# A change to a kernel

A Trainium2 kernel in raw Bass. Each change is traced through the code before it is run; then its result is given, and at the end why.

## The inputs

From the reference program:

~~~python
kernel_name = 'mk_adaln_d1_jaxref_r4_7e2388'
~~~

The reference program's inputs, by name, type and shape:

~~~text
L0_attn_query: float32 [4, 2048, 256]
L0_attn_Wq: float32 [256, 256]
L0_attn_Wk: float32 [256, 256]
L0_attn_Wv: float32 [256, 256]
L0_attn_Wo: float32 [256, 256]
L0_attn_lambda_q1: float32 [8]
L0_attn_lambda_k1: float32 [8]
L0_attn_lambda_q2: float32 [8]
L0_attn_lambda_k2: float32 [8]
L0_attn_subln_w: float32 [16]
L0_ffn_weight: float32 [256, 256]
L0_c: float32 [4, 256]
L0_wmod: float32 [256, 1536]
~~~

## The kernel

This version passes the check below. Parts that the changes do not touch are left out, as marked.

~~~python
from contextlib import ExitStack
import numpy as np
import concourse.bass as bass
from concourse import mybir
ALU = mybir.AluOpType
ACT = mybir.ActivationFunctionType
AX = mybir.AxisListType
F32 = mybir.dt.float32
BF16 = mybir.dt.bfloat16
P = 128
POLY = [0.7355579137802124, 2.0393989086151123, 2.827145576477051, 2.613037347793579, 1.8219317197799683]
LEAD = 1.3595123291015625
# ... lines 13 to 16 left out
ONE_PAIR = float(np.array([0x3F803F80], np.uint32).view(np.float32)[0])
# ... lines 18 to 21 left out
    def __init__(self, eng, sem, start, passed=None):
        self.eng, self.sem, self.start, self.count, self.passed = eng, sem, start, 0, passed
# ... lines 24 to 29 left out
def adaln_diff_attention(nc, x, wqT, wkT, wvT, woT, lq1, lk1, lq2, lk2, subln, wfT, cT, wmod, out):
    B, T, E = x.shape
    HD = lq1.shape[0]
    VD = 2 * HD
    NH = E // VD
    NS = 2 * NH
    NG = NS // 4
    CH = 512
    NC = T // CH
    NB = T // P
    BPC = CH // P
    EC = E // P
    PAIRS = 2
    SLOTS = 3
    PRING = 4
    LAG = 3
    VW = 32
    PARTS = 3
    UNITS = NC * NB
    BODY = 2 * UNITS
    SEGS = 2 * NC
    GP = NG // 2
    assert GP == NC
    QK_ROWS = [(0, 0), (0, 1), (0, 2), (1, 0), (1, 1), (2, 0)]
    ROWS = len(QK_ROWS)
    ROW_RUNS = [(0, 3), (3, 2), (5, 1)]
    KQ = HD * ROWS
    KS_ROWS = KQ + PARTS
    FIRST_TILES = (2, 3, 0, 1)
    BOX = NC + 1
# ... lines 60 to 65 left out
    A_STEPS, E_STEPS = 8, 6
    PIECES = 4
    HALF = NB // 2
    M_BLOCKS = 3
    M_BOUNDS = -(-NB // M_BLOCKS)
    FIRST_BANKS = (0, 1, 4, 5, 2, 3, 4)
    M_STEPS = M_BOUNDS + NC + 1
    CRIT = M_BOUNDS
    LAST = B * GP - 1
    def close(first):
        return [first + p for p in range(PIECES)]
    def part(p):
        return [p // 2 * NB + u for u in ((9, 10, 12, 13) if p % 2 else (0, 1, 2, 4))]
# ... lines 79 to 87 stand in the diff
        b, gp = body // GP, body % GP
        turn = gp == GP - 1 and b < B - 1
        at = {}
        def put(kind, job, tables):
            for i, units in enumerate(tables):
                for p, u in enumerate(units):
                    assert u not in at, (body, kind, i, u)
                    at[u] = (kind, job, i, p)
        if b < B - 1:
            put("a", body + NC, A_TURN if turn else [part(i + (body == 0)) for i in range(A_STEPS)])
            if b > 0:
                put("e", body - GP, E_TURN if turn else outputs(A_STEPS))
# ... lines 100 to 108 stand in the diff
                at[u] = ("m", b + 1, i, PIECES - 1)
        return at
    S_LINKS, E_LINKS, P_LINKS = 7, 6, 4
    D_UNIT, D_BEHIND, D_LINKS = 6, 14, 6
    ALL_SEGS = B * GP * SEGS
# ... lines 114 to 120 stand in the diff
    def shared_block(n):
        return n >= 0 and shared_unit(n // PAIRS) and n % PAIRS == 0
    def shares_below(n):
        if n <= 0:
            return 0
        k, at = divmod(n, PAIRS * NB)
        return SHARES[k] + (shared(k) and at > PAIRS * D_UNIT)
    def exps_below(n):
        return n - shares_below(n)
    RING = [u for u in range(ALL_SEGS * NB) if not shared_unit(u)]
    RING_AT = {u: r for r, u in enumerate(RING)}
# ... lines 132 to 134 left out
            units.insert(units.index(D_BEHIND) + 1, D_UNIT)
        return units
    def body_sums(body):
# ... lines 138 to 150 stand in the diff
    ROW_LOADS = 2 * 2
    EXACT_LOADS = (NG + 1) * ROW_LOADS + NC + 2
    A_STORES = 4 * len(ROW_RUNS) + 1
    DMA = 16
    q_scr = nc.dram_tensor("q_scr", [B, E, ROWS, T], BF16, kind="Internal").ap()
    k_scr = nc.dram_tensor("k_scr", [B, E, ROWS, T], BF16, kind="Internal").ap()
    v_scr = nc.dram_tensor("v_scr", [B, NG, P, NB, 2 * VW], F32, kind="Internal").ap()
    m_scr = nc.dram_tensor("m_scr", [B, NS, PARTS, T], BF16, kind="Internal").ap()
    attn_scr = nc.dram_tensor("attn_scr", [B, E, T], F32, kind="Internal").ap()
    mod_scr = nc.dram_tensor("mod_scr", [B, 2, E], F32, kind="Internal").ap()
    with ExitStack() as ctx:
        def sb(name, shape, dt=F32):
            return ctx.enter_context(nc.sbuf_tensor(name, shape, dt))
        def sem(name):
            return ctx.enter_context(nc.semaphore(name))
# ... lines 166 to 169 left out
        wq, wk, wv, wo, wf = (sb(f"w_{n}", [P, EC, E]) for n in ("q", "k", "v", "o", "f"))
        wmod_sb = sb("wmod_sb", [P, EC, 6 * E])
# ... lines 172 to 175 left out
        gates = sb("gates", [P, 4, E])
# ... lines 177 to 180 left out
        w_low = sb("w_low", [P, EC, E])
# ... lines 182 to 188 left out
        keys = [sb(f"keys{i}", [P, PAIRS, T], BF16) for i in range(2)]
        queries = [sb(f"queries{i}", [P, PAIRS, T], BF16) for i in range(2)]
        values = [sb(f"values{i}", [P, NB, 2, VW]) for i in range(2)]
# ... lines 192 to 203 left out
        seg_a = sb("seg_a", [32, CH // 32, 2 * VD])
        seg_o = sb("seg_o", [32, CH])
        d_y = sb("d_y", [P, 2 * CH])
        d_n = gates[:, :, :].rearrange("p k e -> p (k e)")
        d_probs = wmod_sb[:, :, :].rearrange("p c f -> p (c f)")[:, T // 2:T // 2 + PAIRS * 2 * CH].rearrange("p (r h c) -> p r h c", r=PAIRS, h=2)
        a_x = sb("a_x", [P, BPC, E])
# ... lines 210 to 213 left out
        normed = sb("normed", [P, BPC, E])
        a_hT = sb("a_hT", [P, EC, CH])
        a_qk = sb("a_qk", [P, 4, CH])
# ... lines 217 to 220 left out
        q_sign = sb("q_sign", [P, EC, 2, T], BF16)
        a_parts = sb("a_parts", [P, 4, PARTS, CH], BF16)
        a_v = sb("a_v", [P, NG, BPC, 2, VW])
        e_attn = sb("e_attn", [P, EC, CH])
        e_x = sb("e_x", [P, BPC, E])
        e_gate = sb("e_gate", [P, 2, E])
        e_open_t = sb("e_open_t", [P, 1])
        e_tmp = sb("e_tmp", [P, 2, E])
        e_x2 = sb("e_x2", [P, BPC, E])
# ... lines 230 to 232 left out
        e_y = sb("e_y", [P, BPC, E])
# ... lines 234 to 239 left out
        m_worst = sb("m_worst", [1, 1])
        m_flag = sb("m_flag", [1, 1], mybir.dt.int32)
        m_cols = sb("m_cols", [P, NB, NS])
# ... lines 243 to 248 stand in the diff
        p_parts = (a_parts, probs[:, 0:2, :, :, :].rearrange("p u r h c -> p (u r h c)").bitcast(BF16)[:, 0:4 * PARTS * CH].rearrange("p (i k t) -> p i k t", i=4, k=PARTS))
# ... lines 250 to 262 stand in the diff
        wmod_rest_loaded = sem("wmod_rest_loaded")
        small_loaded = sem("small_loaded")
        qkv_loaded = sem("qkv_loaded")
# ... lines 266 to 307 left out
        e_loaded = sem("e_loaded")
        e_mod_loaded = sem("e_mod_loaded")
        e_product = sem("e_product")
# ... lines 311 to 314 left out
        e_chain = sem("e_chain")
# ... lines 316 to 321 left out
        m_evacuated = sem("m_evacuated")
# ... lines 323 to 326 left out
        exact_split = sem("exact_split")
        exact_product = sem("exact_product")
        exact_evacuated = sem("exact_evacuated")
# ... lines 330 to 336 stand in the diff
        pv_read = sem("pv_read")
        s_chain = sem("s_chain")
        s_chain_n = sem("s_chain_n")
        seg_ms_done = sem("seg_ms_done")
        seg_rs_done = sem("seg_rs_done")
        seg_done = sem("seg_done")
        seg_stored = sem("seg_stored")
# ... lines 344 to 348 left out
        def _(sp):
            def a_load(b, tc):
                sp.dma_start(a_x[:, :, :], x[bass.ds(b, 1), bass.ds(tc * CH, CH), :].rearrange("o (n p) e -> p (o n) e", p=P)).then_inc(a_loaded, DMA)
            def p_load(tc):
                sp.dma_start(p_x[tc % 2][:, :, :], x[0:1, tc * CH:(tc + 1) * CH, :].rearrange("o (n p) e -> p (o n) e", p=P)).then_inc(p_x_loaded[tc % 2], DMA)
            def store_qk(parts, b, tc, i, stored):
                c = i % 2
                for first, n in ROW_RUNS:
                    part = QK_ROWS[first]
                    if i < 2:
                        src = parts[:, i, part[0]:part[0] + 1, :].broadcast_to([P, n, CH])
                    else:
                        src = parts[:, i, 0:n, :]
                    sp.dma_start((q_scr, k_scr)[i // 2][bass.ds(b, 1), c * P:(c + 1) * P, first:first + n, bass.ds(tc * CH, CH)].rearrange("o p r t -> p (o r) t"),
                                 src).then_inc(stored, DMA)
            def store_v(b, tc, stored):
                sp.dma_start(v_scr[bass.ds(b, 1), :, :, bass.ds(tc * BPC, BPC), :].rearrange("o g p n w -> p (o g) (n w)"),
                             a_v[:, :, :, :, :].rearrange("p g n h w -> p g (n h w)")).then_inc(stored, DMA)
            def a_store_qk(job, b, tc, i):
                sp.wait_ge(a_split, (job + 1) * 4 + i + 1)
                store_qk(a_parts, b, tc, i, a_stored)
# ... lines 370 to 372 left out
            def a_wait(jobs):
                sp.wait_ge(a_stored, (jobs + 1) * A_STORES * DMA)
            def e_loads(b, tc):
# ... lines 376 to 381 stand in the diff
            def e_store(b, tc, evacuated):
                sp.wait_ge(e_evacuated, evacuated)
                sp.dma_start(out[bass.ds(b, 1), bass.ds(tc * CH, CH), :].rearrange("o (n p) e -> p (o n) e", p=P), e_y[:, :, :]).then_inc(e_stored, DMA)
            def rows_of(b, g, buf, loaded, t=slice(0, T)):
                for half in range(2):
                    for tile, scr in ((queries[buf], q_scr), (keys[buf], k_scr)):
                        src = scr[bass.ds(b, 1), bass.ds(g * 4 * HD + half * 2 * HD, 2 * HD), :, t]
                        sp.dma_start(tile[64 * half:64 * half + KQ, :, t], src.rearrange("o (s d) r t -> (d r) (o s) t", d=HD)).then_inc(loaded, DMA)
            def first_rows(tc):
                sp.wait_ge(p_stored[tc % 2], (tc // 2 + 1) * (4 * len(ROW_RUNS) * DMA))
                sp.wait_ge(p_v_stored, (tc + 1) * DMA)
                rows_of(0, 0, 0, p_rows_loaded[tc], slice(tc * CH, (tc + 1) * CH))
                sp.dma_start(values[0][:, tc * BPC:(tc + 1) * BPC, :, :].rearrange("p n h w -> p n (h w)"),
                             v_scr[0:1, 0:1, :, tc * BPC:(tc + 1) * BPC, :].rearrange("o u p n w -> p (o u n) w")).then_inc(p_rows_loaded[tc], DMA)
            def group_rows(b, g, buf):
                rows_of(b, g, buf, group_loaded[buf])
                src = v_scr[bass.ds(b, 1), bass.ds(g, 1), :, :, :]
                sp.dma_start(values[buf][:, :, :, :].rearrange("p n h w -> p n (h w)"),
                             src.rearrange("o u p n w -> p (o u n) w")).then_inc(group_loaded[buf], DMA)
            def maxima_rows(b, g, buf, loaded):
                for half in range(2):
                    at = 64 * half + KQ
                    src = m_scr[bass.ds(b, 1), bass.ds(g * 4 + half * 2, 2), :, :]
                    sp.dma_start(queries[buf][at:at + PARTS, :, :], src.rearrange("o s i t -> (o i) s t")).then_inc(loaded, DMA)
            def group_maxima(b, g, buf):
                maxima_rows(b, g, buf, group_loaded[buf])
            def first_maxima(loaded, t=slice(0, T)):
                for half in range(2):
                    at = 64 * half + KQ
                    for s in range(PAIRS):
                        head = half * 2 + s
                        sp.dma_start(queries[0][at:at + PARTS, s, t], m_parts[head * PARTS:(head + 1) * PARTS, t]).then_inc(loaded, DMA)
            def m_store(b, stored):
                for k in range(NC):
                    at = slice(k * CH, (k + 1) * CH)
                    sp.dma_start(m_scr[bass.ds(b, 1), :, :, at].rearrange("o h i t -> (o h i) t"), m_parts[:, at]).then_inc(stored, DMA)
            sp.dma_start(c_sb[:, :, :], cT.rearrange("(c p) b -> p c b", p=P)).then_inc(c_loaded, DMA)
            p_load(0)
            sp.dma_start(wmod_sb[:, :, 0:2 * E], wmod[:, 0:2 * E].rearrange("(c p) f -> p c f", p=P)).then_inc(wmod_loaded, DMA)
            p_load(1)
            sp.dma_start(wmod_sb[:, :, 2 * E:6 * E], wmod[:, 2 * E:6 * E].rearrange("(c p) f -> p c f", p=P)).then_inc(wmod_rest_loaded, DMA)
# ... lines 423 to 457 left out
            for b in range(B):
                sp.wait_ge(m_flag_set, b + 1)
                exact = sp.value_load(m_flag[0:1, 0:1], min_val=0, max_val=1)
                with sp.If(exact > 0):
                    runs = sp.snap(exact_runs, min_val=0, max_val=B - 1)
                    if b > 0:
                        sp.wait_ge(group_loaded[0], loads_of(0, b * GP) * DMA)
# ... lines 465 to 468 left out
                    with sp.Fori(0, NG) as g:
                        rows_of(b, g, 0, m_rows_loaded)
                        wait_alone(sp, m_scores, (runs * NG + g + 1) * (4 * NB), sp_passed)
# ... lines 472 to 478 left out
                for gp in range(GP):
                    body = b * GP + gp
                    turn = gp == GP - 1 and b < B - 1
                    if 0 < b < B - 1:
                        if gp == 0:
                            e_modulation(b - 1)
                        e_loads(b - 1, gp)
                    elif b == B - 1 and gp < 2:
                        if gp == 0:
                            e_modulation(b - 1)
                        e_loads(b - 1, 2 * gp)
                    elif b == B - 1 and gp == 2:
                        e_modulation(b)
                    if gp == 0:
                        group_rows(b, gp * 2 + 1, 1)
                        group_maxima(b, gp * 2 + 1, 1)
                    for s in range(SEGS):
                        if b < B - 1:
# ... lines 497 to 500 left out
                            if s == 5 and body + 1 < (B - 1) * GP:
                                a_load((body + 1) // GP + 1, (body + 1) % GP)
                            if s == 6 and turn:
                                sp.wait_ge(m_evacuated, (b + 2) * M_STEPS)
                                first_maxima(group_loaded[0])
                                m_store(b + 1, m_stored)
                                sp.wait_ge(m_stored, (b + 2) * (NC * DMA))
                            if s == 7 and b > 0:
                                e_store(b - 1, gp, (body - GP + 1) * E_STEPS)
                        elif gp < 2:
                            if s == 3:
                                e_loads(b - 1, 2 * gp + 1)
# ... lines 513 to 534 stand in the diff
                            if turn:
# ... lines 536 to 543 stand in the diff
        @block.gpsimd
        def _(pool):
            def clear(tile, word):
                nc.gpsimd.memset(tile[:, :, :].rearrange("p s t -> p (s t)").bitcast(F32), word).then_inc(consts_set, 1)
            nc.gpsimd.memset(neg_half[:, :], -0.5).then_inc(consts_set, 1)
            clear(keys[0], ONE_PAIR)
# ... lines 550 to 566 left out
            def a_split_parts(job, i):
                src = a_qk[:, i, :]
# ... lines 569 to 572 left out
                link.then(nc.gpsimd.tensor_copy(a_parts[:, i, 0, :], src))
                link.then(nc.gpsimd.tensor_tensor(a_rest[:, :], src, a_parts[:, i, 0, :], ALU.subtract))
                link.then(nc.gpsimd.tensor_copy(a_parts[:, i, 1, :], a_rest[:, :]))
                nc.gpsimd.tensor_tensor(a_parts[:, i, 2, :], a_rest[:, :], a_parts[:, i, 1, :], ALU.subtract).then_inc(a_split, 1)
                pool.wait_ge(a_split, (job + 1) * 4 + i + 1)
            def e_power(job):
                pool.wait_ge(e_var, job + 1)
                nc.gpsimd.tensor_tensor(e_rstd[:, :], e_ve[:, :], neg_half[:, 0:BPC], ALU.pow).then_inc(e_rstd_done, 1)
            a_power(0)
            pool.wait_ge(a_normed, 1)
            nc.gpsimd.memset(a_v[:, :, :, :, :], 0.0).then_inc(consts_set, 1)
            pool.wait_ge(consts_set, 3)
            nc.gpsimd.memset(a_v[:, :, :, :, VD:VD + 1], 1.0).then_inc(consts_set, 1)
            nc.gpsimd.memset(ones[:, :], 1.0).then_inc(consts_set, 1)
            a_power(1)
            clear(keys[1], ONE_PAIR)
            def rest(tc, p):
# ... lines 590 to 593 left out
                nc.gpsimd.tensor_tensor(p_rest[p % 2], a_qk[:, i, :], p_parts[tc % 2][:, i, 0, :], ALU.subtract).then_inc(p_rest_done, 1)
# ... lines 595 to 610 left out
            for body in range(B * GP):
                b, gp = body // GP, body % GP
                for s in range(SEGS):
                    if b < B - 1:
                        if s in SPLITS and shared(body * SEGS + s):
                            pool.wait_ge(d_done, SHARES[body * SEGS + s] + 1)
                        for i in SPLITS.get(s, ()):
                            a_split_parts(body + NC, i)
                        if s == SEGS - 1 and body + 1 < (B - 1) * GP:
                            a_power(body + 1 + NC)
                        if b > 0 and s == 4:
# ... lines 622 to 629 stand in the diff
        @block.scalar
        def _(act):
            for w, src in ((wq, wqT), (wk, wkT), (wv, wvT)):
# ... lines 633 to 635 left out
            def turned(tc):
                if tc == 0:
                    act.wait_ge(cols_done, 1)
                for i in range(EC):
                    act.wait_ge(p_turned, tc * EC + i + 1)
                    nc.scalar.activation(p_hT[tc % 2][:, i, :], ps[:, i, :], ACT.Identity, bias=cols_sb[:, 0, i, 0:1], scale=cols_sb[:, 1, i, 0:1]).then_inc(p_turned_read, 1)
            def projected(tc, p):
# ... lines 643 to 647 left out
                if i < 2:
                    nc.scalar.activation(a_qk[:, i, :], ps[:, 2 + i, :], ACT.Copy, scale=SCALING).then_inc(p_projected_read, 1)
                else:
                    nc.scalar.activation(a_qk[:, i, :], ps[:, 2 + i, :], ACT.Copy, accum_out=a_sum[:, i - 2, tc:tc + 1]).then_inc(p_projected_read, 1)
# ... lines 652 to 654 left out
                nc.scalar.activation(p_parts[tc % 2][:, i, 0, :], a_qk[:, i, :], ACT.Copy).then_inc(p_head, 1)
# ... lines 656 to 681 left out
            for k in range(NC):
                act.wait_ge(m_product, CRIT + 1 + k + 1)
                nc.scalar.activation(m_parts[:, k * CH:(k + 1) * CH], ps[0:PARTS * NS, k, :], ACT.Copy).then_inc(p_maxima, 1)
            act.wait_ge(p_stored[1], 2 * (4 * len(ROW_RUNS) * DMA))
            for body in range(B * GP):
                for n in range(2 * BODY):
# ... lines 688 to 696 left out
                    nc.scalar.activation(probs_of(unit)[:, n % PAIRS, :, :], slots[slot_of(body, n)], ACT.Exp).then_inc(exp_done, 1)
        @block.tensor
        def _(pe):
            def columns(kinds, bank):
                for n, kind in enumerate(kinds):
                    for i in range(EC):
                        for c in range(EC):
                            last = nc.tensor.matmul(bank[:, (n * EC + i) * B:(n * EC + i + 1) * B], wmod_sb[:, c, kind * E + i * P:kind * E + (i + 1) * P], silu[:, c, :],
# ... lines 705 to 708 left out
            columns((0, 1), ps[:, 7, :]).then_inc(cols_product, 1)
# ... lines 710 to 714 left out
            def token_product(hT, w, n, c, bank):
                for j in range(0, P, 32):
                    last = nc.tensor.matmul(bank[j:j + 32, (n % 2) * E:(n % 2 + 1) * E], hT[:, c, n * P + j:n * P + j + 32], w[:, c, :],
                                            start=(c == 0), stop=(c == EC - 1))
                return last
            def feature_product(w, f, hT, half, c, bank):
                t = slice(half * (CH // 2), (half + 1) * (CH // 2))
# ... lines 722 to 730 left out
            def e_piece(i, p, bank):
                if i < 2:
                    return token_product(e_attn, wo, i * 2 + p // 2, p % 2, bank)
                if i < 4:
# ... lines 735 to 752 stand in the diff
                    last = nc.tensor.matmul(bank[0:PARTS * NS, n * P:(n + 1) * P], m_split[:, k * BPC + n, :, :].rearrange("p s i -> p (s i)"), ident_bf[:, :],
                                            start=True, stop=True)
                return last
            def m_step(m, i, bank=aux):
                if i == 0:
                    pe.wait_ge(m_open, m + 1)
                if i < M_BOUNDS:
                    for blk in range(M_BLOCKS * i, min(M_BLOCKS * (i + 1), NB)):
                        for c in range(EC):
                            at = (blk % M_BLOCKS) * (NS * BOX) + c * (NS // EC) * BOX
                            for sign in range(2):
                                last = nc.tensor.matmul(bank[:, at:at + (NS // EC) * BOX], q_sign[:, c, sign, blk * P:(blk + 1) * P],
                                                        box_w[:, c, sign, :, :].rearrange("p h k -> p (h k)"), start=(sign == 0), stop=(sign == 1))
                elif i == CRIT:
# ... lines 767 to 772 left out
            def scores(body, u, n):
                (buf, tc), blk = place_of(body, u // NB), u % NB
                before = body * (2 * BODY) + n - SLOTS
                if shared_block(before):
                    pe.wait_ge(d_read, shares_below(before) + 1)
                else:
                    pe.wait_ge(exp_done, SLOTS + exps_below(before + 1))
                for half in range(2):
                    at = 64 * half
                    last = nc.tensor.matmul(slots[slot_of(body, n)][:, half, :], keys[buf][at:at + KS_ROWS, n % PAIRS, blk * P:(blk + 1) * P],
                                            queries[buf][at:at + KS_ROWS, n % PAIRS, tc * CH:(tc + 1) * CH], start=True, stop=True)
                last.then_inc(scores_ready, 1)
            def weighted(body, u):
                seg, blk = u // NB, u % NB
                buf = place_of(body, seg)[0]
                if blk == 0:
                    pe.wait_ge(pv_read, body * SEGS + seg + 1)
                unit = body * BODY + u
                pe.wait_ge(exp_done, SLOTS + exps_below(PAIRS * (unit + 1)))
# ... lines 792 to 799 left out
            def turn(tc):
# ... lines 801 to 809 left out
            for tc in range(NC):
                pe.wait_ge(p_turned_read, (tc + 1) * EC)
                for j, i in enumerate(FIRST_TILES):
                    if tc > 0:
                        pe.wait_ge(p_projected_read, (tc - 1) * 4 + j + 1)
                    for p in range(PIECES):
                        last = a_piece(2 + i, p, ps[:, 2 + i, :], p_hT[tc % 2])
                    last.then_inc(p_projected, 1)
                if tc < NC - 1:
                    turn(tc + 1)
                for j in range(2):
                    if tc > 0:
                        pe.wait_ge(p_valued_read, (tc - 1) * 2 + j + 1)
                    for p in range(PIECES):
                        last = a_piece(6 + j, p, ps[:, 6 + j, :], p_hT[tc % 2])
                    last.then_inc(p_valued, 1)
            for i in range(M_BOUNDS):
                if i == NC:
                    pe.wait_ge(p_bounded, NC * 4)
                m_step(0, i, ps[:, FIRST_BANKS[i], :])
# ... lines 830 to 834 left out
            columns((3, 4), ps[:, 6, :])
            nc.tensor.matmul(ps[:, 6, 2 * EC * B:2 * EC * B + 1], ones[:, :], w_sum[:, :], start=True, stop=True)
            def gate_rows(n, kind):
                for c in range(EC):
                    last = nc.tensor.matmul(ps[0:B, 7, n * E:(n + 1) * E], silu[:, c, :], wmod_sb[:, c, kind * E:(kind + 1) * E], start=(c == 0), stop=(c == EC - 1))
                return last
            m_step(0, CRIT, ps[:, FIRST_BANKS[CRIT], :])
            gate_rows(0, 2)
            for k in range(NC):
                m_step(0, CRIT + 1 + k, ps[:, k, :])
            gate_rows(1, 5).then_inc(late_product, 1)
            pe.wait_ge(p_maxima, NC)
            pe.wait_ge(cols_done, 2)
            pe.wait_ge(setup_done, 1)
            pe.wait_ge(out_loaded, 2 * DMA)
# ... lines 850 to 855 stand in the diff
                pe.reg_mov(behind, 1)
                pe.br_lt(exact, 1, on_true=f"pe_ready_{b}", on_false=f"pe_exact_{b}").branch_hint(skip_hint)
                with nc.body(f"pe_exact_{b}", valid_engines=[pe.engine]):
                    if b > 0:
                        for u in body_sums(b * GP - 1)[BODY - LAG:]:
                            weighted(b * GP - 1, u)
                    pe.reg_mov(behind, 0)
                    runs = pe.snap(exact_runs, min_val=0, max_val=B - 1)
                    pe.wait_ge(m_evacuated, (b + 1) * M_STEPS)
                    pe.wait_ge(pv_read, b * (GP * SEGS) + 1)
                    with pe.Fori(0, NG) as g:
                        pe.wait_ge(m_rows_loaded, (runs * EXACT_LOADS + (g + 1) * ROW_LOADS) * DMA)
                        for n in range(4 * NB):
                            head, blk = n // NB, n % NB
                            pair, at = head // 2, 64 * (head % 2)
                            pe.wait_ge(m_reduced, (runs * NG + g) * (4 * NB) + n + 1)
                            for k in range(NC):
                                last = nc.tensor.matmul(ps[:, 4 * (n % 2) + k, :], queries[0][at:at + KQ, pair, blk * P:(blk + 1) * P],
                                                        keys[0][at:at + KQ, pair, k * CH:(k + 1) * CH], start=True, stop=True)
                            last.then_inc(m_scores, 1)
                    wait_alone(pe, m_reduced, (runs + 1) * NG * (4 * NB) + 2, pe_passed)
                    wait_alone(pe, exact_split, runs + 1, pe_passed)
                    for k in range(NC):
                        if k > 0:
                            pe.wait_ge(exact_evacuated, runs * NC + k)
                        m_transposes(k, aux).then_inc(exact_product, 1)
                    wait_alone(pe, exact_evacuated, (runs + 1) * NC, pe_passed)
                    wait_alone(pe, m_rows_loaded, (runs + 1) * (EXACT_LOADS * DMA), pe_passed)
                    pe.reg_add(exact_runs, exact_runs, 1)
                    pe.br(f"pe_ready_{b}")
# ... lines 886 to 892 stand in the diff
                            pe.wait_ge(p_rows_loaded[u // BPC], CHUNK_LOADS * DMA)
                        if body == 0 and u < UNITS and u % NB == 0:
                            pe.wait_ge(p_maxima_loaded[u // NB], 4 * DMA)
                        elif u % NB == 0 and place_of(body, u // NB)[1] == 0:
                            pe.wait_ge(group_loaded[place_of(body, u // NB)[0]], loads_of(place_of(body, u // NB)[0], body) * DMA)
                        if u == BODY - HALF and gp == GP - 1 and b < B - 1:
                            skip_hint = pe.mark_branch_hint_location()
                        for n in (PAIRS * u, PAIRS * u + 1):
# ... lines 901 to 903 left out
                        elif gp > 0:
                            weighted(body - 1, sums_before[u - LAG])
                        elif b > 0:
                            with pe.If(pe.snap(behind, min_val=0, max_val=1) > 0):
                                weighted(body - 1, sums_before[u - LAG])
                        if u not in steps:
                            continue
                        kind, job, i, p = steps[u]
                        if before and (kind == "m" or p == 0):
                            bkind, bjob, bi = before
                            if bkind == "a":
                                pe.wait_ge(a_evacuated, (bjob - NC) * A_STEPS + bi + 1)
                            elif bkind == "e":
                                pe.wait_ge(e_evacuated, bjob * E_STEPS + bi + 1)
                            else:
                                pe.wait_ge(m_evacuated, bjob * M_STEPS + bi + 1)
                        before = (kind, job, i)
                        if kind == "m":
                            m_step(job, i)
                        elif kind == "a":
                            if i == 0 and p == 0:
                                pe.wait_ge(a_normed, job + 1)
                            elif i == 2 and p == 0:
                                pe.wait_ge(a_evacuated, (job - NC) * A_STEPS + 2)
                            last = a_piece(i, p, aux)
                            if p == PIECES - 1:
                                last.then_inc(a_product, 1)
                        else:
                            if i == 0 and p == 0:
                                pe.wait_ge(e_evacuated, job * E_STEPS)
                                pe.wait_ge(e_loaded, (job + 1) * 3 * DMA)
                            elif i == 2 and p == 0:
                                pe.wait_ge(e_normed, job + 1)
                            elif i == 4 and p == 0:
                                pe.wait_ge(e_evacuated, job * E_STEPS + 4)
# ... lines 939 to 946 left out
        def _(dve):
# ... lines 948 to 974 left out
            V.memset(e_open_t[:, :], 0.0).then_inc(pv_read, 1)
# ... lines 976 to 991 left out
            def bounds(i, tc):
                src, at, c = a_qk[:, i, :], slice(tc, tc + 1), i % 2
# ... lines 994 to 1023 left out
            def e_evacuate(job, i, bank=aux):
                if i == 0:
                    dve.wait_ge(e_loaded, (job + 1) * 3 * DMA)
                    dve.wait_ge(e_mod_loaded, (job // NC + 1) * 2 * DMA)
                if i == 4:
                    dve.wait_ge(e_stored, (job + 1) * DMA)
                link = Chain(dve, e_chain, job * E_LINKS + (0, 1, 4, 4, 4, 5)[i])
                dve.wait_ge(e_product, job * E_STEPS + i + 1)
                b, two = job // NC, bank.rearrange("p (n e) -> p n e", n=2)
                n0 = (i % 2) * 2
                if i in (2, 3):
                    V.tensor_scalar(e_hT[:, i - 2, :], bank, cols_sb[:, 3, i - 2, b:b + 1], cols_sb[:, 2, i - 2, b:b + 1], ALU.mult, ALU.add).then_inc(e_evacuated, 1)
                    return
                gate, base, dst = (0, e_x, e_x2) if i < 2 else (1, e_x2, e_y)
                link.then(V.tensor_tensor(e_tmp[:, :, :], two, e_gate[:, gate:gate + 1, :].broadcast_to([P, 2, E]), ALU.mult))
                V.tensor_tensor(dst[:, n0:n0 + 2, :], e_tmp[:, :, :], base[:, n0:n0 + 2, :], ALU.add).then_inc(e_evacuated, 1)
                dve.wait_ge(e_evacuated, job * E_STEPS + i + 1)
# ... lines 1041 to 1068 left out
            def segment_sums(body, s):
                link = Chain(dve, s_chain, (body * SEGS + s) * S_LINKS)
                if body or s:
                    dve.wait_ge(seg_stored, (body * SEGS + s) * DMA)
                dve.wait_ge(pv_done, PRING + body * BODY + (s + 1) * NB)
                V.transpose(seg_t[:, :, :].rearrange("p c d -> p (c d)"), pv).then_inc(pv_read, 1)
                dve.wait_ge(pv_read, body * SEGS + s + 2)
                link.then(V.reciprocal(seg_r[:, :], seg_t[:, :, VD]))
                link.then(V.tensor_scalar(seg_rc[:, :], seg_r[:, :], coef[:, 0:1], None, ALU.mult))
                link.then(V.tensor_tensor(seg_w[:, :, :], seg_t[:, :, 0:VD], seg_rc[:, :].rearrange("p (c o) -> p c o", o=1).broadcast_to([P, NQ, VD]), ALU.mult))
                link.then(V.tensor_copy(seg_w2[:, :, :], seg_w[64:128, :, :]))
                link.then(V.tensor_tensor(seg_d[:, :, :], seg_w[0:64, :, :], seg_w2[:, :, :], ALU.add))
                link.then(V.tensor_tensor(seg_sq[:, :, :], seg_d[:, :, :], seg_d[:, :, :], ALU.mult))
                link.then(V.tensor_reduce(seg_ss[0:64, :], seg_sq[:, :, :], axis=AX.X, op=ALU.add))
                V.tensor_scalar(seg_ms[:, :], seg_ss[0:64, :], 1.0 / VD, EPS, ALU.mult, ALU.add).then_inc(seg_ms_done, 1)
            def segment_norms(body, s):
                dve.wait_ge(seg_rs_done, body * SEGS + s + 1)
                V.tensor_tensor(seg_n[:, :, :], seg_d[:, :, :], seg_rs[:, :].rearrange("p (c o) -> p c o", o=1).broadcast_to([64, NQ, VD]), ALU.mult).then_inc(s_chain_n, 1)
                dve.wait_ge(s_chain_n, (body * SEGS + s) * 2 + 1)
                for h in range(2):
                    q = slice(32 * h, 32 * h + 32)
                    last = V.scalar_tensor_tensor(seg_a[:, :, h * VD:(h + 1) * VD], seg_n[q, :, :], 1.0 - LAMBDA_INIT,
# ... lines 1091 to 1097 stand in the diff
                link.then(V.tensor_reduce(m_mean[:, :], a_sum[:, :, :], axis=AX.X, op=ALU.add))
                for sign in range(2):
                    last = V.tensor_scalar(box[:, :, sign, NC], m_mean[:, :], 1.0 / T, None, ALU.mult)
# ... lines 1101 to 1114 left out
            def m_evacuate(link, m, i, bank=aux):
                dve.wait_ge(m_product, m * M_STEPS + i + 1)
                if i < M_BOUNDS:
# ... lines 1118 to 1121 left out
                    V.tensor_tensor(m_slack[:, first * NS:over * NS], cols, bound[:, :, NC], ALU.subtract).then_inc(m_evacuated, 1)
                    if i == M_BOUNDS - 1:
                        dve.wait_ge(m_evacuated, m * M_STEPS + M_BOUNDS)
# ... lines 1125 to 1127 left out
                elif i == CRIT:
                    V.tensor_reduce(m_worst[:, :], bank[0:1, 0:P], axis=AX.X, op=ALU.max).then_inc(m_evacuated, 1)
                    dve.wait_ge(m_evacuated, m * M_STEPS + CRIT + 1)
                    V.tensor_scalar(m_flag[:, :], m_worst[:, :], MAX_SLACK, None, ALU.is_gt).then_inc(m_flag_set, 1)
                else:
                    k = i - CRIT - 1
                    V.tensor_copy(m_parts[:, k * CH:(k + 1) * CH], bank[0:PARTS * NS, :]).then_inc(m_evacuated, 1)
# ... lines 1135 to 1166 left out
            V.memset(m_mean[:, :], 0.0).then_inc(m_evacuated, NC)
# ... lines 1168 to 1192 left out
            for b in range(B):
                dve.wait_ge(m_flag_set, b + 1)
                exact = dve.value_load(m_flag[0:1, 0:1], min_val=0, max_val=1)
                with dve.If(exact > 0):
                    runs = dve.snap(exact_runs, min_val=0, max_val=B - 1)
                    with dve.Fori(0, NG) as g:
                        for n in range(4 * NB):
                            head, blk = n // NB, n % NB
                            shead = 2 * (head % 2) + head // 2
                            wait_alone(dve, m_scores, (runs * NG + g) * (4 * NB) + n + 1, dve_passed)
                            V.tensor_reduce(m_cols[:, blk, bass.ds(g * 4 + shead, 1)], ps[:, 4 * (n % 2):4 * (n % 2) + 4, :], axis=AX.XY, op=ALU.max).then_inc(m_reduced, 1)
                    wait_alone(dve, m_reduced, (runs + 1) * NG * (4 * NB) + 2, dve_passed)
                    maxima_split(Chain(dve, exact_chain, runs * P_LINKS, dve_passed), exact_split)
                    dve.wait_ge(m_stored, (b + 1) * (NC * DMA))
                    for k in range(NC):
                        wait_alone(dve, exact_product, runs * NC + k + 1, dve_passed)
                        V.tensor_copy(m_parts[:, k * CH:(k + 1) * CH], aux[0:PARTS * NS, :]).then_inc(exact_evacuated, 1)
# ... lines 1210 to 1213 left out
                for gp in range(GP):
                    body = b * GP + gp
                    steps, followed = steps_of(body), None
                    for u in range(BODY):
                        seg = body * SEGS + u // NB
                        if u == M_TURN[0] - 18 and gp == GP - 1 and b < B - 1:
                            link = m_means(b + 1)
                            m_sizes(link)
                        if u in steps and steps[u][3] == PIECES - 1:
                            kind, job, i, p = steps[u]
# ... lines 1224 to 1226 left out
                                m_evacuate(link, job, i)
                            elif kind == "a":
                                a_evacuate(job, i, job // NC, job % NC)
# ... lines 1230 to 1235 stand in the diff
                            segment_norms((seg - 1) // SEGS, (seg - 1) % SEGS)
                        if followed and not 2 <= u % NB <= 5:
                            follow(*followed)
                            followed = None
                        if u % NB == 6 and shared(seg):
                            share_rest(seg)
# ... lines 1242 to 1255 stand in the diff
    import concourse.bacc as _bacc
    from concourse.bass_utils import run_bass_kernel_spmd as _run
    nc = _bacc.Bacc("TRN2", target_bir_lowering=False, num_devices=1)
# ... lines 1259 to 1272 left out
    for i, (shape, dtype) in enumerate(_OUTS):
# ... lines 1274 to 1277 left out
~~~

## The check

Each version is built for the chip and then run in the instruction-level simulator with its race detector on. The run must end, and the outputs must be finite and agree with the reference within bounds. A version can fail by a data race, a semaphore race, a deadlock, NaN or inf, wrong values, a read of memory that it has not written, or a refusal by the build. The simulator fills memory that was never written with NaN and refuses most reads of bytes that still belong to an earlier tile. The race detector takes semaphore waits and drains, with what follows from them, as order. Queue order serves between TensorE's matmuls and transposes, except in the row-tile case below; on another engine it does not order a compute instruction's write after an earlier compute instruction's read, whatever the distance. It also counts as data races, when nothing orders them, two engines on one PSUM bank and 32-partition quadrant, reads included; two matmuls from different row tiles of one tiling mode into one bank and quadrant; and two Pool instructions in which different Q7 cores both read or both write the same 16 partitions, the cores being counted from each operand's start partition. A wait on an engine's compute instruction covers its earlier compute instructions. Most reads of SBUF or PSUM bytes last written under another tensor's name are refused, padding included.

## Change 1, to the kernel above

~~~diff
--- before.py
+++ after.py
@@ -79,9 +79,8 @@
     A_TURN = [part(p) for p in range(7)] + [close(3 * NB + 7)]
     E_TURN = [close(3 * NB + 13), close(4 * NB + 3), part(10), close(5 * NB + 7), part(12), close(6 * NB + 14)]
     M_TURN = [4 * NB + 13, 4 * NB + 14, 4 * NB + 15, 5 * NB + 12, 5 * NB + 13, 5 * NB + 14] + [6 * NB + 8 + k for k in range(NC + 1)]
-    E_LAST = [[close(2 * NB + 12), close(3 * NB + 4), close(3 * NB + 12), close(4 * NB + 4), close(4 * NB + 9), close(4 * NB + 13)],
-              [close(5 * NB + 4), close(5 * NB + 9), close(6 * NB + 4), close(6 * NB + 9), close(6 * NB + 13), close(7 * NB + 4)],
-              [close(7 * NB + 8), close(7 * NB + 12)]]
+    LATE = LAST - 1
+    E_LATE = [[2 * NG // 2 + 2 + 8 * tc + d for d in (0, 1, 3, 4, 5, 6)] for tc in range(NC - 1)]
     def outputs(p):
         return [part(p), part(p + 1), part(p + 3), part(p + 4), part(p + 5), part(p + 6)]
     def steps_of(body):
@@ -100,9 +99,13 @@
         elif gp < 2:
             put("e", (b - 1) * NC + 2 * gp, outputs(2))
             put("e", (b - 1) * NC + 2 * gp + 1, outputs(9))
-        elif body == LAST:
-            for tc, tables in enumerate(E_LAST):
-                put("e", b * NC + tc, tables)
+        else:
+            for tc, places in enumerate(E_LATE):
+                for i, p in enumerate(places):
+                    if LATE + p // (2 * SEGS) == body:
+                        for q, u in enumerate(part(p % (2 * SEGS))):
+                            assert u not in at, (body, tc, i, u)
+                            at[u] = ("e", b * NC + tc, i, q)
         if turn:
             for i, u in enumerate(M_TURN):
                 assert u not in at, (body, "m", i, u)
@@ -114,7 +117,7 @@
     def shared(k):
         b, gp, seg = k // (GP * SEGS), k // SEGS % GP, k % SEGS
         turn = gp == GP - 1 and b < B - 1
-        return k % (GP * SEGS) > 0 and k // SEGS != LAST and not (turn and seg >= 3)
+        return k % (GP * SEGS) > 0 and not (turn and seg >= 3)
     SHARES = [sum(shared(j) for j in range(k)) for k in range(ALL_SEGS + 1)]
     def shared_unit(unit):
         return shared(unit // NB) and unit % NB == D_UNIT
@@ -138,13 +141,15 @@
         return [seg * NB + u for seg in range(SEGS) for u in sums_of(body * SEGS + seg)]
     def summed(unit):
         return unit // NB * NB + sums_of(unit // NB).index(unit % NB) + 1
-    TAIL_E = [(NC - 2, i) for i in range(len(E_LAST[-1]), E_STEPS)] + [(NC - 1, i) for i in range(E_STEPS)]
+    TAIL_E = [(NC - 2, E_STEPS - 1)] + [(NC - 1, i) for i in range(E_STEPS)]
     LAST_JOB = (B - 1) * NC
     SPLITS = {1: (0,), 2: (1, 2), 3: (3,)}
     M_LINKS = 2 + 4 + M_BOUNDS + 1 + P_LINKS
     GROUP_LOADS = 2 * 2 + 2 + 1
     CHUNK_LOADS, TURN_LOADS = 2 * 2 + 1, 2 * 2 + 1 + 4
     def loads_of(buf, body):
+        if buf > 1:
+            return GROUP_LOADS
         if buf == 1:
             return (body + 1) * GROUP_LOADS
         return sum(TURN_LOADS if k % GP == 0 else GROUP_LOADS for k in range(1, body + 1))
@@ -243,6 +248,10 @@
         m_split = sb("m_split", [P, NB, NS, PARTS], BF16)
         m_rest = w_low[:, :, :].rearrange("p c (n s) -> p (c n) s", s=NS)
         m_parts = wmod_sb[0:PARTS * NS, :, :].rearrange("p c f -> p (c f)").bitcast(BF16)[:, 0:T]
+        keys += [a_qk[:, :, :].rearrange("p i c -> p (i c)").bitcast(BF16).rearrange("p (s t) -> p s t", s=PAIRS), q_sign[:, 0, :, :]]
+        queries += [a_v[:, :, :, :, :].rearrange("p g n h w -> p (g n h w)").bitcast(BF16).rearrange("p (s t) -> p s t", s=PAIRS), q_sign[:, 1, :, :]]
+        v_words = a_parts[:, :, :, :].rearrange("p i k t -> p (i k t)").bitcast(F32)
+        values += [v_words[:, i * (2 * NB * VW):(i + 1) * (2 * NB * VW)].rearrange("p (n h w) -> p n h w", n=NB, h=2) for i in range(2)]
         p_hT = (a_hT, e_hT)
         p_x = (a_x, e_x)
         p_rest = (a_rest[:, :], e_tmp[:, :, :].rearrange("p n e -> p (n e)"))
@@ -250,13 +259,19 @@
         ps = ctx.enter_context(nc.psum_tensor("ps", [P, 8, 512], F32))
         slots = [ps[:, 2 * s:2 * s + 2, :] for s in range(SLOTS)]
         pv = ps[:, 6, :]
+        aux = ps[:, 7, :]
         def slot_of(body, n):
             return (body * 2 * BODY + n) % SLOTS
         def place_of(body, s):
-            return (s % 2, s // 2) if body == LAST else (s // NC, s % NC)
+            if body < LATE:
+                return s // NC, s % NC
+            return s % 4, (body - LATE) * 2 + s // 4
+        def group_of(body, s):
+            return (min(body, LATE) % GP) * 2 + place_of(body, s)[0]
+        def tail_bank(tc, i):
+            return aux if tc < NC - 1 else (pv, aux)[i % 2]
         def probs_of(unit):
             return d_probs if shared_unit(unit) else probs[:, RING_AT[unit] % PRING, :, :, :]
-        aux = ps[:, 7, :]
         sp_passed, pool_passed, pe_passed, dve_passed = (sem(f"{e}_passed") for e in ("sp", "pool", "pe", "dve"))
         consts_set = sem("consts_set")
         c_loaded = sem("c_loaded")
@@ -330,7 +345,8 @@
         exact_chain = sem("exact_chain")
         exact_done = sem("exact_done")
         m_stored = sem("m_stored")
-        group_loaded = [sem(f"group_loaded{i}") for i in range(2)]
+        group_loaded = [sem(f"group_loaded{i}") for i in range(4)]
+        late_cleared = sem("late_cleared")
         scores_ready = sem("scores_ready")
         exp_done = sem("exp_done")
         pv_done = sem("pv_done")
@@ -376,6 +392,11 @@
                 for c in range(EC):
                     sp.dma_start(e_attn[:, c, :], attn_scr[bass.ds(b, 1), c * P:(c + 1) * P, bass.ds(tc * CH, CH)].rearrange("o p t -> p (o t)")).then_inc(e_loaded, DMA)
                 sp.dma_start(e_x[:, :, :], x[bass.ds(b, 1), bass.ds(tc * CH, CH), :].rearrange("o (n p) e -> p (o n) e", p=P)).then_inc(e_loaded, DMA)
+            def last_loads():
+                t = slice((NC - 1) * CH, NC * CH)
+                sp.dma_start(e_attn[:, 0, :], attn_scr[B - 1:B, 0:P, t].rearrange("o p t -> p (o t)")).then_inc(e_loaded, DMA)
+                sp.dma_start(e_attn[0:P - 32, 1, :], attn_scr[B - 1:B, P:E - 32, t].rearrange("o p t -> p (o t)")).then_inc(e_loaded, DMA)
+                sp.dma_start(e_x[:, :, :], x[B - 1:B, t, :].rearrange("o (n p) e -> p (o n) e", p=P)).then_inc(e_loaded, DMA)
             def e_modulation(b):
                 for i in range(2):
                     sp.dma_start(e_gate[:, i, :], mod_scr[bass.ds(b, 1), i, :].broadcast_to([P, E])).then_inc(e_mod_loaded, DMA)
@@ -513,22 +534,31 @@
                             if s in (5, 7):
                                 tc = 2 * gp + (s == 7)
                                 e_store(b - 1, tc, ((b - 1) * NC + tc + 1) * E_STEPS)
-                        elif body == LAST:
-                            if s in (2, 4, 6):
-                                sp.wait_ge(seg_stored, (body * SEGS + s) * DMA)
-                                e_loads(b, s // 2 - 1)
-                            if s in (5, 7):
-                                e_store(b, (s - 5) // 2, (LAST_JOB + (s - 5) // 2 + 1) * E_STEPS)
-                        if s == SEGS - 1 and gp < GP - 1:
+                        elif (body - LATE) * SEGS + s in (4, 8, 12):
+                            tc = (body - LATE) * 2 + s // 4 - 1
+                            sp.wait_ge(seg_stored, (body * SEGS + s) * DMA)
+                            e_loads(b, tc)
+                            if tc > 0:
+                                e_store(b, tc - 1, (LAST_JOB + tc) * E_STEPS)
+                        elif body == LAST and s == SEGS - 1:
+                            sp.wait_ge(seg_stored, (body * SEGS + s) * DMA)
+                            last_loads()
+                        if b == B - 1 and gp == 0 and s in (1, 2):
+                            sp.wait_ge(late_cleared, 2)
+                            group_rows(b, 2 * GP - 3 + s, 1 + s)
+                            group_maxima(b, 2 * GP - 3 + s, 1 + s)
+                        if s == SEGS - 1 and gp < GP - 1 and body < LATE:
                             sp.wait_ge(pv_done, PRING + (body + 1) * BODY)
                             group_rows(b, gp * 2 + 3, 1)
                             group_maxima(b, gp * 2 + 3, 1)
                         sp.wait_ge(seg_done, body * SEGS + s + 1)
-                        half, tc = place_of(body, s)
-                        sp.dma_start(attn_scr[bass.ds(b, 1), bass.ds((gp * 2 + half) * 32, 32), tc * CH:(tc + 1) * CH].rearrange("o p t -> p (o t)"),
+                        if body * SEGS + s == ALL_SEGS - 1:
+                            break
+                        group, tc = group_of(body, s), place_of(body, s)[1]
+                        sp.dma_start(attn_scr[bass.ds(b, 1), bass.ds(group * 32, 32), tc * CH:(tc + 1) * CH].rearrange("o p t -> p (o t)"),
                                      seg_o[:, :]).then_inc(seg_stored, DMA)
                         if s == NC:
-                            if gp < GP - 1:
+                            if gp < GP - 1 and body < LATE:
                                 sp.wait_ge(pv_done, PRING + body * BODY + UNITS)
                                 group_rows(b, gp * 2 + 2, 0)
                                 group_maxima(b, gp * 2 + 2, 0)
@@ -536,8 +566,8 @@
                                 a_wait(body + 1)
                                 sp.wait_ge(pv_done, PRING + body * BODY + UNITS)
                                 group_rows(b + 1, 0, 0)
-                sp.wait_ge(seg_stored, (b + 1) * (GP * SEGS * DMA))
-            e_loads(B - 1, NC - 1)
+                if b < B - 1:
+                    sp.wait_ge(seg_stored, (b + 1) * (GP * SEGS * DMA))
             for tc in (NC - 2, NC - 1):
                 e_store(B - 1, tc, (LAST_JOB + tc + 1) * E_STEPS)
             sp.wait_ge(e_stored, (B * NC + 1) * DMA)
@@ -622,8 +652,12 @@
                             e_power(body - GP)
                     elif gp < 2 and s in (1, 5):
                         e_power((b - 1) * NC + 2 * gp + (s == 5))
-                    elif body == LAST and s in (3, 5, 7):
-                        e_power(LAST_JOB + (s - 3) // 2)
+                    elif (body - LATE) * SEGS + s in (5, 9, 13):
+                        e_power(LAST_JOB + (body - LATE) * 2 + s // 4 - 1)
+                    if body == LATE - 2 and s == 0:
+                        pool.wait_ge(m_evacuated, B * M_STEPS)
+                        for tile in keys[2:]:
+                            nc.gpsimd.memset(tile.rearrange("p s t -> p (s t)").bitcast(F32), ONE_PAIR).then_inc(late_cleared, 1)
                     pool.wait_ge(seg_ms_done, body * SEGS + s + 1)
                     nc.gpsimd.tensor_tensor(seg_rs[:, :], seg_ms[:, :], neg_half[0:64, :], ALU.pow).then_inc(seg_rs_done, 1)
             e_power(LAST_JOB + NC - 1)
@@ -735,18 +769,17 @@
                     return transposed(normed, i - 2, p, bank)
                 return token_product(e_hT, wf, (i - 4) * 2 + p // 2, p % 2, bank)
             def e_whole(job, i):
-                if i == 0:
-                    pe.wait_ge(e_loaded, (job + 1) * 3 * DMA)
                 if (job - LAST_JOB, i) == TAIL_E[0]:
                     pe.wait_ge(e_evacuated, job * E_STEPS + i)
-                elif (job - LAST_JOB, i) == TAIL_E[1]:
-                    pe.wait_ge(pv_read, B * GP * SEGS + 1)
+                elif i == 0:
+                    pe.wait_ge(e_loaded, (job + 1) * 3 * DMA)
+                    pe.wait_ge(seg_done, ALL_SEGS)
                 else:
                     pe.wait_ge(e_evacuated, job * E_STEPS + i - (0 if i == 4 else 1))
                 if i == 2:
                     pe.wait_ge(e_normed, job + 1)
                 for p in range(PIECES):
-                    last = e_piece(i, p, (aux, pv)[i % 2])
+                    last = e_piece(i, p, tail_bank(job - LAST_JOB, i))
                 last.then_inc(e_product, 1)
             def m_transposes(k, bank):
                 for n in range(BPC):
@@ -850,6 +883,7 @@
             exact_runs = pe.alloc_register("pe_exact_runs")
             pe.reg_mov(exact_runs, 0)
             behind = pe.alloc_register("pe_behind")
+            before = None
             for b in range(B):
                 pe.wait_ge(m_flag_set, b + 1)
                 exact = pe.value_load(m_flag[0:1, 0:1], min_val=0, max_val=1)
@@ -886,7 +920,7 @@
                 nc.switch_bb(f"pe_ready_{b}")
                 for gp in range(GP):
                     body = b * GP + gp
-                    steps, before = steps_of(body), None
+                    steps = steps_of(body)
                     sums, sums_before = body_sums(body), body_sums(body - 1) if body else None
                     for u in range(BODY):
                         if body == 0 and u < NB and u % BPC == 0:
@@ -1091,7 +1125,8 @@
                                                   subln_sb[q, :].rearrange("p (o d) -> p o d", o=1).broadcast_to([32, NQ, VD]), ALU.mult, ALU.mult)
                 last.then_inc(s_chain_n, 1)
                 dve.wait_ge(s_chain_n, (body * SEGS + s) * 2 + 2)
-                V.transpose(seg_o[:, :], seg_a[:, :, :].rearrange("p c d -> p (c d)")).then_inc(seg_done, 1)
+                out_tile = seg_o[:, :] if body * SEGS + s < ALL_SEGS - 1 else e_attn[P - 32:P, EC - 1, :]
+                V.transpose(out_tile, seg_a[:, :, :].rearrange("p c d -> p (c d)")).then_inc(seg_done, 1)
             HH = NS // EC
             def m_means(m):
                 link = Chain(dve, m_chain, m * M_LINKS)
@@ -1230,6 +1265,8 @@
                             else:
                                 e_evacuate(job, i)
                             followed = (kind, job, i)
+                        if u % NB == 1 and seg % (GP * SEGS) > 0:
+                            segment_sums((seg - 1) // SEGS, (seg - 1) % SEGS)
                         if u % NB == 5 and seg % (GP * SEGS) > 0:
                             if shared(seg):
                                 share_read(seg)
@@ -1242,14 +1279,14 @@
                         if u == BODY - 4 and body + 1 < (B - 1) * GP:
                             a_stats(body + 1 + NC)
                             a_apply(body + 1 + NC)
-                        if u % NB == NB - 1:
+                        if u % NB == NB - 1 and (seg + 1) % (GP * SEGS) == 0:
                             segment_sums(body, u // NB)
-                            if (seg + 1) % (GP * SEGS) == 0 and body < LAST:
+                            if body < LAST:
                                 segment_norms(body, u // NB)
-            e_evacuate(LAST_JOB + TAIL_E[0][0], TAIL_E[0][1], (aux, pv)[TAIL_E[0][1] % 2])
+            e_evacuate(LAST_JOB + TAIL_E[0][0], TAIL_E[0][1], tail_bank(*TAIL_E[0]))
             segment_norms(LAST, SEGS - 1)
             for tc, i in TAIL_E[1:]:
-                e_evacuate(LAST_JOB + tc, i, (aux, pv)[i % 2])
+                e_evacuate(LAST_JOB + tc, i, tail_bank(tc, i))
                 follow("e", LAST_JOB + tc, i)
 _OUTS = [((4, 2048, 256), "float32")]
 def kernel(**inputs):
~~~

### Trace

1. The diff, in order:
- E_LAST becomes E_LATE, with LATE=14. `steps_of` places batch 3's output jobs in bodies 14 and 15.
- `shared` drops its LAST exclusion.
- TAIL_E becomes (2,5) and then (3,0..5); `loads_of` covers buf>1.
- keys/queries/values gain buffers 2 and 3 as views of a_qk, q_sign, a_v and a_parts.
- `aux` moves up; `place_of` changes; `group_of` and `tail_bank` are new.
- `group_loaded` grows to 4 and `late_cleared` is new.
- SP gets `last_loads`, new load and store places, and a `break` before the last seg_o store.
- Pool gets new e_power places and two memsets.
- PE: `e_whole` waits and banks change; `before` survives across bodies.
- DVE: the last transpose goes to e_attn[96:128,1]; `segment_sums` moves to u%16==1 of the next segment; the tail banks change.

2. Constants. T=2048 and E=256 give NC=4, NB=16, BPC=4, EC=2. The 32-row groups give NG=8, so GP=4, SEGS=8, BODY=128, LAST=15, NS=32, HD=8, KQ=48, KS_ROWS=51, M_STEPS=11.

3. E_LATE. Places are 10,11,13,14,15,16 / 18,19,21,22,23,24 / 26,27,29,30,31,32. The first five sit in body 14, 16..31 in body 15, and 32 would be body 16, so it is dropped. It is job 14 step 5, exactly TAIL_E[0]. Parts are distinct, so the asserts hold.

4. Groups. Body 14 s=0..3 gives buf 0..3 at tc 0 and s=4..7 tc 1; body 15 gives tc 2 and 3. `group_of` gives 4..7 for both. Buf 0 gets group 4 at body 13 s=4 (`gp * 2 + 2`), and buf 1 gets group 5 at body 13 s=7. Buffers 2 and 3 get `2 * GP - 3 + s`, which is 6 and 7. `loads_of(1,14)`=15*7, and the SP code issues 4+4+4+3=15 loads. Buffers 2 and 3 get 4+1+2=7 DMAs, equal to GROUP_LOADS. PE waits where tc==0, so all four are waited for in body 14.

5. View sizes. a_qk is 4*512 words = 4096 bf16 = 2*2048. a_v is 8*4*2*32=2048 words, the same. q_sign[:,0] and q_sign[:,1] are each [P,2,2048] bf16. a_parts is 3072 words, and the two values take 2048. All fit, and each keeps its tensor's name.

6. Are the old bytes free before the memsets? Pool at body 12 s=0 runs `pool.wait_ge(m_evacuated, B * M_STEPS)`, 44. DVE reaches that after its m_product waits, so PE's q_sign reads are over, and DVE's a_qk accesses are earlier on DVE. Pool's own reads of a_qk end with `pool.wait_ge(a_split, ...)`. SP then waits `late_cleared` 2 before loading. Reads of a_parts and a_v by store DMAs were covered by `a_wait(body + 1)` at body 11. Batch 3 has no A jobs. Closed.

7. Is any row read unwritten? PE reads rows 0..50 and 64..114. Keys: 48 rows by DMA, three ones-rows by the memset. Queries: 48 rows plus three maxima rows by `group_maxima`. m_scr for batch 3 was waited for at body 11 s=6. Values are loaded whole.

8. The later sums. DVE now reads pv at u%16==1. The last sum of a segment is issued by PE at u%16==2 (LAG 3), and PE's next-segment sum at u%16==3 waits pv_read. DVE's evacuations before that are at u%16==0 at the latest (E_TURN piece 61..64). PE at u=64 needs only segment 3's sums, so it gets there without DVE's read. Evacuations at u=4 and share_read at u=5 follow the sums. Pool's rs for s-1 precedes its next e_power, and norms at u=5 wait for it: no cycle. Batch ends keep the flush at u=15.

9. SP's new waits.
- Body 14 s=4: seg_stored 116, load tc 0; PE uses it at place 10 (seg 5).
- Body 15 s=0: seg_stored 120. Segment 119's sums run at body 15 u=1 and its norms at u=5, and SP stored it at the end of the previous trip. Then e_store waits 13*6=78, evacuated at body 15 u=4.
- Body 15 s=4: e_store waits 84, reached at segment 4 u=4.
e_loads(1) is issued near job 12's step 5, but e_attn and e_x are read only in steps 0 and 1, whose evacuations precede segment 119's seg_done on DVE. Steps 4 and 5 use e_x2. Closed.

10. e_power. Indices 5, 9, 13 give jobs 12, 13, 14; their step 1 places 11, 19, 27 lie in segments 5, 1 (body 15), 5 (body 15). Pool arrives in time, and the next segment's rs follows. e_gate is rewritten at body 14 start, after SP waited for job 11's evacuations.

11. `before` across bodies adds only waits on evacuations DVE performs earlier, for example step 4 of job 12 at body 14 u=125, before body 15 u=0.

12. Sharing in LAST. `shares_below` at the end has k=128, where `shared(128)` is false by k%32==0 and SHARES has 129 entries. d_probs takes words 1024..3071 of wmod_sb, m_parts words 0..1023: disjoint. With segment 7 shared, its sum order ends 14, 6, 15, so PE's tail must take body_sums. The tail's printed range (lines 939 to 946) is left out. The exact branch prints `body_sums(b * GP - 1)[BODY - LAG:]`, but the tail line itself cannot be read.

13. The last segment. SP at LAST s=7 waits seg_stored 127 and loads e_attn[:,0], e_attn[0:96,1] and e_x. Group 7 rows are 224..255, e_attn partitions 96..127 of chunk 1, and DVE writes these. The sets are disjoint, and [32,512] matches seg_o. Job 14's reads of e_attn were evacuated in segment 5, so both writers come after. `break` leaves 127 stores, and the last `segment_sums` waits for 127. e_loaded still gets three DMAs.

14. Tail. (2,5) writes aux after job 14's step 4 is evacuated. (3,0) writes pv after e_loaded and `pe.wait_ge(seg_done, ALL_SEGS)`, so DVE's pv read and e_attn write are over. Step 1 writes aux after e_evacuated 90, which counts (2,5). Steps 2 to 5 each wait for the evacuation two back. DVE: evacuation (2,5), norms, then (3,0). PE's wait on seg_done therefore does not hold up (2,5). e_store 14 waits 90, and step 4 of job 15 waits for that store. No cycle.

15. Weighing. The riskiest new access is buffers 2 and 3 over a_qk, q_sign, a_v and a_parts; `pool.wait_ge(m_evacuated, B * M_STEPS)` with `sp.wait_ge(late_cleared, 2)` and the earlier `a_wait` close it. The e_attn split is closed by the seg_done wait. What remains is unseen tail code under sharing. A pass is forecast.

Verdict before the run: it passes the check (chance of passing: 80 in 100).

### Result

The version passed the check. It also gave the right result on a Trainium2 chip.

## Why change 1 passed

A near version failed with a data race:

~~~text
PsumBankConflict: PSUM bank conflict (core 0): PE WRITE(ps) and the earlier DVE READ(ps) both use PSUM bank 7, partitions 0-31, and nothing orders them: the earlier instruction is DVE instruction #3449 and engine PE is only synchronized with DVE instructions through #3436.
Prior Instruction I-51639 : DVE TensorTensor wait:S[e_product]>=77 out=[dt.float32@e_tmp_set:[[512, 128], [1, 512]]] in=[dt.float32@ps_set+3584:[[4096, 128], [1, 512]], dt.float32@e_gate_set+256:[[512, 128], [0, 2], [1, 256]]] op=AluOpType.mult  update:S[e_chain]++1
[cut]
~~~

From that version to this one:

~~~diff
--- before.py
+++ after.py
@@ -884,4 +884,5 @@
             pe.reg_mov(exact_runs, 0)
             behind = pe.alloc_register("pe_behind")
+            before = None
             for b in range(B):
                 pe.wait_ge(m_flag_set, b + 1)
@@ -920,5 +921,5 @@
                 for gp in range(GP):
                     body = b * GP + gp
-                    steps, before = steps_of(body), None
+                    steps = steps_of(body)
                     sums, sums_before = body_sums(body), body_sums(body - 1) if body else None
                     for u in range(BODY):
~~~

The easiest place to break is the seam between bodies 14 and 15. `E_LATE` puts job 12's steps at places 10, 11, 13, 14, 15 and 16. Step 4 (place 15) ends at body 14 u=125, and step 5 (place 16) begins at body 15 u=0. Both use `aux`, bank 7.

PE may overwrite bank 7 only after DVE's evacuation has read it. For step 5 the only such wait comes from `before`: `pe.wait_ge(e_evacuated, bjob * E_STEPS + bi + 1)`, here 12*6+4+1 = 77. Step 5 has no wait of its own; the printed ones belong to steps 0, 2 and 4.

The near version reset `before` to None in each body, so body 15's first step skipped that wait. Its message names that DVE read: a multiply of bank 7 waiting on `e_product` 77, which is job 12 step 4. PE was synchronized only through an earlier DVE instruction. Setting `before = None` once, before the batch loop, restores the wait.

In the old kernel the printed schedules let no e job run from one body into the next (job 14 ran on only into the tail, where `e_whole` has its own waits), and an e job's step 0 has its own `pe.wait_ge(e_evacuated, job * E_STEPS)`.

The deciding rule, from the check and the PSUM skill page: two engines must not touch one bank and quadrant without order.

The trace in hindsight. The forecast was right. Step 11 met the deciding edit but tested it only for a cycle, as waits it "adds"; it never named the bank 7 overwrite they prevent.

Step 8 is false at "at u%16==0 at the latest": `close(6 * NB + 14)` ends at u=113, which is 1 mod 16. It is harmless: that evacuation precedes `segment_sums` on DVE, and PE's next-segment sum comes at u=115.

Step 14 is false at "Steps 2 to 5 each wait for the evacuation two back": step 4 waits for job*6+4, the evacuation of step 3, one back.

Step 6's "Batch 3 has no A jobs" is wrong as worded: A jobs 12 to 15 are batch 3's, run in bodies 8 to 11.

Step 12 rested on the left-out PE tail; the pass settles that doubt.

To carry over. When a schedule change lets one job's steps on a shared PSUM bank cross a loop-body boundary, check that the variable carrying the last step's evacuation wait survives that boundary.
